# A change to a kernel

A Trainium2 kernel in raw Bass. Each change is traced through the code before it is run; then its result is given, and at the end why.

## The inputs

From the reference program:

~~~python
kernel_name = 'mk_adaln_d2_jaxref_r8_912b45'
~~~

The reference program's inputs, by name, type and shape:

~~~text
L0_attn_x: float32 [2, 2048, 128]
L0_attn_Wq: float32 [128, 128]
L0_attn_Wk: float32 [128, 128]
L0_attn_Wv: float32 [128, 128]
L0_ffn_w_gate: float32 [352, 128]
L0_ffn_w_up: float32 [352, 128]
L0_ffn_w_down: float32 [128, 352]
L0_c: float32 [2, 128]
L0_wmod: float32 [128, 768]
L1_attn_qk: float32 [128, 128]
L1_attn_ov: float32 [128, 128]
L1_ffn_gate_w: float32 [8, 128]
L1_ffn_lb_bias: float32 [8]
L1_ffn_expert_gate_w: float32 [8, 64, 128]
L1_ffn_expert_up_w: float32 [8, 64, 128]
L1_ffn_expert_down_w: float32 [8, 128, 64]
L1_ffn_shared_gate_w: float32 [128, 128]
L1_ffn_shared_up_w: float32 [128, 128]
L1_ffn_shared_down_w: float32 [128, 128]
L1_c: float32 [2, 128]
L1_wmod: float32 [128, 768]
~~~

## The kernel

This version passes the check below. Parts that the changes do not touch are left out, as marked.

~~~python
from contextlib import ExitStack
import concourse.bass as bass
import numpy as np
from concourse import mybir
P = 128
BATCH, SEQ, D = 2, 2048, 128
TILES = SEQ // P
GROUP = 4
GROUPS = TILES // GROUP
BANK = 512
INNER = 352
BLOCK = 16
EXPERTS, EI, SI = 8, 64, 128
PAIRS = EXPERTS // 2
UNITS = PAIRS + 1
K_TILES = -(-INNER // P)
K_SIZE = [min(P, INNER - k * P) for k in range(K_TILES)]
LN_EPS = 1e-5
BIG = 1e30
ROUND = 1.5 * 2.0 ** 22
TIES_DOWN = 1.0 - 2.0 ** -22
EXPONENT = 0x7F800000
# ... lines 23 to 25 left out
AX = mybir.AxisListType
F32, BF16, I32 = mybir.dt.float32, mybir.dt.bfloat16, mybir.dt.int32
# ... lines 28 to 53 left out
FFN_LAG, DOWN_LAG = 6, 8
# ... lines 55 to 99 left out
def build(nc, x, cos, sin, wq, wk, wv, w_gate, w_up, w_down, c0, wmod0, qk, ov, gate_w, lb_bias,
          e_gate, e_up, e_down, s_gate, s_up, s_down, c1, wmod1, out):
    ctx = ExitStack()
    with ctx:
        def sb(name, shape, dt=F32):
            return ctx.enter_context(nc.sbuf_tensor(name, shape, dt))
        def sem(name):
            return ctx.enter_context(nc.semaphore(name))
# ... lines 108 to 110 left out
        RAW = ["c", "wq", "wk", "wv", "gate_w"]
        raw = sb("raw", [P, len(RAW), P])
        RAW_AT = {name: n for n, name in enumerate(RAW)}
# ... lines 114 to 118 left out
        wv_s = sb("wv_s", [P, BATCH, P])
        FP4_W = 2 * K_TILES * P + INNER
        FP4_BLOCKS = FP4_W // BLOCK
        fp4_s = sb("fp4_s", [P, 3, FP4_BLOCKS])
        ov_raw = sb("ov_raw", [P, P])
        wqT, wqrT, wkT, wkrT = (sb(n, [P, P]) for n in ("wqT", "wqrT", "wkT", "wkrT"))
        wv_g = sb("wv_g", [P, BATCH, P])
        qk_sb = sb("qk_sb", [P, P])
        ov_g = sb("ov_g", [P, BATCH, P])
        w_guT = sb("w_guT", [P, 2 * INNER])
        w_dg = sb("w_dg", [P, BATCH, K_TILES, P])
        router_T = sb("router_T", [P, EXPERTS])
        lb_row = sb("lb_row", [P, EXPERTS])
        silu_c = sb("silu_c", [P, 2 * BATCH])
        mod_row = sb("mod_row", [P, BATCH, 2, P])
        ga1_row = sb("ga1_row", [P, BATCH, P])
        COLUMNS = ((0, 0), (0, 1), (1, 0), (1, 1), (1, 3), (1, 4), (1, 5), (0, 2), (0, 5))
        GB1, GA0, GB0 = 6, 7, 8
        mod_col = sb("mod_col", [P, BATCH, len(COLUMNS)])
        ident = sb("ident", [P, P])
        ident_b = sb("ident_b", [P, P], BF16)
        ones = sb("ones", [P, P])
# ... lines 141 to 151 left out
        tick = sb("tick", [P, 1])
# ... lines 153 to 155 left out
        mod_next = sb("mod_next", [P, len(COLUMNS)])
        mod_now = sb("mod_now", [P, len(COLUMNS)])
        hT = sb("hT", [P, SEQ])
        hT_all = sb("hT_all", [P, BATCH * SEQ])
        fp4_raw, fp4_abs = hT_all[:, 0:FP4_W], hT_all[:, FP4_W:2 * FP4_W]
        q_parts, k_parts, h_parts = ([sb(f"{n}_high", [P, SEQ], F32R), sb(f"{n}_low", [P, SEQ], F32R)]
                                     for n in ("q", "k", "h"))
        rope_t = sb("rope_t", [P, 4, BANK])
# ... lines 164 to 171 stand in the diff
        row_max = sb("row_max", [P, 2, GROUP])
        neg_max = sb("neg_max", [P, 2])
        rsum = sb("rsum", [P, 2])
        xq = sb("xq", [P, GROUP * P])
        qa = sb("qa", [P, BANK])
        qp = sb("qp", [P, BANK])
        ha = sb("ha", [P, INNER])
        hp = sb("hp", [P, INNER])
# ... lines 180 to 196 left out
        MOE_DEPTH = 4
        moe_s, moe_y = (probs[:, 0, n * 2 * BANK:(n + 1) * 2 * BANK].rearrange("p (k n) -> p k n", n=BANK)
                        for n in range(2))
        moe_h = probs[:, 1, :].rearrange("p (k n) -> p k n", n=BANK)
        moe_h_parts = [t[:].rearrange("p (k n) -> p k n", n=BANK) for t in k_parts]
        moe_in = q_parts[0][:].rearrange("p (k part n) -> p k part n", part=2, n=BANK)
        moe_w = [t[:, 0:3 * UNITS * P] for t in h_parts]
        DOWN_AT = 2 * UNITS * P
        ps = ctx.enter_context(nc.psum_tensor("ps", [P, 8 * BANK], F32))
# ... lines 206 to 215 stand in the diff
        x_first_loaded = sem("x_first_loaded")
        rope_first_loaded = sem("rope_first_loaded")
        fp4_w_loaded = sem("fp4_w_loaded")
# ... lines 219 to 222 left out
        consts = sem("consts")
        zeroed = sem("zeroed")
        setup_act = sem("setup_act")
        setup_dve = sem("setup_dve")
# ... lines 227 to 232 stand in the diff
        xn0_ready = sem("xn0_ready")
        proj_ready = sem("proj_ready")
        v_proj_ready = sem("v_proj_ready")
        roped = sem("roped")
        q_ready = sem("q_ready")
# ... lines 238 to 247 left out
        copied = sem("copied")
# ... lines 249 to 293 left out
        fp4_at = {"g": 0, "u": K_TILES * P, "d": 2 * K_TILES * P}
        def fp4_rows(name):
# ... lines 296 to 321 stand in the diff
                sp.dma_start(fp4_raw[:, at:at + whole * P].rearrange("p (k h) -> p k h", h=P),
                             w[0:whole * P, :].rearrange("(k p) h -> p k h", p=P)).then_inc(fp4_w_loaded, 16)
                sp.dma_start(fp4_raw[0:INNER - whole * P, at + whole * P:at + (whole + 1) * P],
# ... lines 325 to 335 stand in the diff
                for g in range(EDGE_TILE // GROUP, GROUPS):
                    sp.wait_ge(v_ready, b * 2 * GROUPS + g + 1)
                    if b and g == EDGE_TILE // GROUP:
                        sp.wait_ge(x_attn, (b - 1) * SLOTS + TILES)
                    done = b * (GROUPS - EDGE_TILE // GROUP) + g - EDGE_TILE // GROUP
                    if done:
                        sp.wait_ge(v_edge_loaded, 16 * done)
                    tiles = slice(g * GROUP - EDGE_TILE, (g + 1) * GROUP - EDGE_TILE)
                    sp.dma_start(v_edge[P - 1:P, tiles, :], v_sb[0:1, g * GROUP:(g + 1) * GROUP, :]).then_inc(v_edge_loaded, 16)
            EDGES = BATCH * (GROUPS - EDGE_TILE // GROUP)
            sp.wait_ge(v_edge_loaded, 16 * EDGES)
            sp.wait_ge(x_attn, (BATCH - 1) * SLOTS + TILES)
            for n, (shared, pairs) in enumerate(((s_gate, e_gate), (s_up, e_up), (s_down, e_down))):
# ... lines 349 to 353 left out
                else:
                    sp.dma_start(moe_raw[:, at + 1:at + UNITS, :].rearrange("h q (a i) -> h (q a) i", a=2),
                                 pairs.rearrange("e h i -> h e i")).then_inc(moe_w_loaded, 16)
            for b in range(BATCH):
                for g in range(GROUPS):
                    sp.wait_ge(out_ready, b * GROUPS + g + 1)
                    sp.dma_start(out_view[:, bass.ds(b * TILES + g * GROUP, GROUP), :],
                                 x_sb[:, bass.ds(b * TILES + g * GROUP, GROUP), :]).then_inc(out_stored, 16)
            sp.wait_ge(out_stored, 16 * BATCH * GROUPS)
# ... lines 363 to 368 stand in the diff
                pool.memset(fp4_raw[K_SIZE[-1]:P, at:at + P], 0.0).then_inc(zeroed, 1)
            pool.wait_ge(zeroed, 3)
            pool.memset(mask0[:], 0.0).then_inc(zeroed, 1)
            pool.memset(mask1[:], 0.0).then_inc(zeroed, 1)
            pool.memset(half[:], -0.5).then_inc(zeroed, 1)
            pool.memset(ones[:], 1.0).then_inc(zeroed, 1)
            pool.memset(v_sb[:, :, P:V_W], 1.0).then_inc(zeroed, 1)
            pool.memset(unpick[:], 0.0).then_inc(zeroed, 1)
# ... lines 377 to 384 stand in the diff
                               pattern=[[-1, P]], channel_multiplier=1).then_inc(consts, 1)
            uv = unpick[:].rearrange("p q (a i) -> p q a i", a=2)
            pool.affine_select(out=uv, in_=uv, compare_op=ALU.not_equal, fill=-BIG, base=0,
                               pattern=[[-2, PAIRS], [-1, 2], [0, EI]], channel_multiplier=1).then_inc(consts, 1)
            pool.wait_ge(consts, 4)
            pool.tensor_copy(ident_b[:], ident[:]).then_inc(consts, 1)
# ... lines 391 to 393 left out
            def scale_and_shift(kinds, n):
                rows = slice(0, kinds)
# ... lines 396 to 398 left out
                pool.tensor_scalar(minus_mean[:, rows, :], mv[:, rows, :, 0], -1.0, None, ALU.mult)
                pool.tensor_tensor(rstd[:, rows, :], veps[:, rows, :], half[:, rows, :], ALU.pow).then_inc(rstd_ready[0], 1)
                pool.wait_ge(rstd_ready[0], n)
                pool.tensor_tensor(shift[:, rows, :], minus_mean[:, rows, :], rstd[:, rows, :],
                                   ALU.mult).then_inc(shift_ready, 1)
# ... lines 404 to 415 stand in the diff
                    first = b * TILES + g * GROUP
                    def add_shift(t):
                        pool.wait_ge(h_scaled, first + t + 1)
                        pool.tensor_tensor(tiles[t], tiles[t], mod_row_now[:, 0, :], ALU.add).then_inc(h_shifted, 1)
                    for t in range(GROUP):
                        pool.wait_ge(xn1_ready, first + t + 1)
                        pool.tensor_tensor(tiles[t], tiles[t], mod_row_now[:, 1, :], ALU.mult).then_inc(h_scaled, 1)
# ... lines 423 to 468 left out
                for s in range(SLOTS):
# ... lines 470 to 487 left out
                        scale_and_shift(1 + (at(NORM2_SLOT) is not None), b * 2 * GROUPS + s // GROUP + 1)
                    if at(NORM2_SLOT + 2) is not None:
# ... lines 490 to 515 stand in the diff
                mm.then_inc(turned, 1)
# ... lines 517 to 550 stand in the diff
                start, width = score_chunks(layer, i)[c]
                last = c == len(score_chunks(layer, i)) - 1
                full = width // P * P
                tile = slice(i * P, (i + 1) * P)
                def products(cols, stop):
                    passes = ((0, 0), (0, 1), (1, 0))
                    for n, (q, k) in enumerate(passes):
                        mm = pe.matmul(ps[:, cols], q_parts[q][:, tile], keys[k][:, cols],
                                       start=(n == 0), stop=(stop and n == len(passes) - 1))
                    return mm
                beyond = 2 if width > full else 0
                within = beyond if full < BANK and edge_by_vector(layer, i) else 0
                mm = products(slice(start, start + full + within), not last)
                if last:
                    mm = pe.matmul(ps[:, start + full - P:start + full + within], ident_b[:],
                                   (mask0, mask1)[layer][:, 0:P + within], start=False, stop=True)
                    if beyond > within:
                        alone = slice(start + full, start + full + 2)
                        products(alone, False)
                        mm = pe.matmul(ps[:, alone], ident_b[:], mask0[:, P:P + 2], start=False, stop=True)
                mm.then_inc(scores_ready, 1)
            def project_v_of(batch, g, weights):
                for t in range(GROUP):
                    mm = pe.matmul(bank(UP, t * P, (t + 1) * P), hT[:, (g * GROUP + t) * P:(g * GROUP + t + 1) * P],
                                   weights[:, bass.ds(batch, 1), :].rearrange("p a n -> p (a n)"),
                                   start=True, stop=True)
                mm.then_inc(v_proj_ready, 1)
            def first_values_and_scores(b, batch):
                pe.wait_ge(roped, (b + 1) * 4 * GROUPS + 4)
# ... lines 580 to 587 stand in the diff
                def out_of_bank(key):
                    pe.wait_ge(copied, TURN_AT[b, *key] + 1)
                def turn_group(key):
                    kind, g = key
                    if kind in ("fp4_first", "fp4_rest"):
# ... lines 593 to 595 left out
                        for t in range(*FP4_PARTS[part]):
                            mm = pe.transpose(bank(TURN, t * P, (t + 1) * P), xq[:, t * P:(t + 1) * P], ident[:])
                        mm.then_inc(turned, 1)
# ... lines 599 to 659 left out
                def values(s, c):
# ... lines 661 to 667 left out
                    for k, (j, size) in enumerate(chunks[c]):
                        n = TURNS_BEFORE[layer, i] + c
                        mm = pe.matmul(bank(OUT_AT, 0, V_W), probsT[0:size, n % 4, k * P:(k + 1) * P],
                                       v_sb[0:size, j, :], start=(c == 0 and k == 0),
                                       stop=(c == len(chunks) - 1 and k == len(chunks[c]) - 1))
                    mm.then_inc(pv_done, 1)
                def gate_up(n):
                    g, t = divmod(n, GROUP)
                    if t < 2:
# ... lines 677 to 682 stand in the diff
                    if early_group(s, K0_SLOT) is not None:
                        pe.wait_ge(roped, b * 4 * GROUPS + 4 * early_group(s, K0_SLOT) + 2)
                    if early_group(s, Q0_SLOT) is not None:
                        pe.wait_ge(roped, b * 4 * GROUPS + 4 * early_group(s, Q0_SLOT) + 4)
                    if early_group(s, V0_SLOT) is not None:
                        pe.wait_ge(v_ready, b * 2 * GROUPS + early_group(s, V0_SLOT) + 1)
                    if group_at(n + FFN_LAG, Q1_SLOT) is not None:
                        pe.wait_ge(q_ready, b * Q_READY + 2 * GROUPS + group_at(n + FFN_LAG, Q1_SLOT) + 1)
# ... lines 691 to 694 left out
                def turn_hq(n):
                    pe.wait_ge(hq_ready, b * TILES + n + 1)
                    bank_free(("hq", n))
                    for k, size in enumerate(K_SIZE):
                        mm = pe.transpose(bank(TURN, k * P, (k + 1) * P, size),
                                          hq[:, n % 2, k * P:k * P + size], ident[:])
# ... lines 701 to 712 stand in the diff
                        return
                    pe.wait_ge(gu_used, b * TILES + min(s - FFN_LAG, TILES))
                    if g is not None:
                        pe.matmul(bank(GATE), qk_sb[:], hT[:, g * BANK:(g + 1) * BANK],
# ... lines 717 to 721 left out
                def logits(g):
# ... lines 723 to 725 left out
                    if b + 1 < BATCH and g >= GROUPS - 2:
                        pe.wait_ge(roped, (b + 1) * 4 * GROUPS + 4)
                    if g < 3:
                        pe.wait_ge(v_ready, b * 2 * GROUPS + GROUPS + min(g + 3, GROUPS))
                    for t in range(GROUP):
                        mm = pe.matmul(bank(UP, t * EXPERTS, (t + 1) * EXPERTS), hT_group[:, t * P:(t + 1) * P],
                                       router_T[:], start=True, stop=True)
                    mm.then_inc(logits_ready, 1)
                for s in range(SLOTS):
                    following = len(score_chunks(*divmod(s + 1, TILES))) if s + 1 < SLOTS else 0
# ... lines 736 to 741 stand in the diff
                    project_1(s)
                    for c in range(max(n, following - 1)):
# ... lines 744 to 753 left out
                        if 1 <= c < n:
# ... lines 755 to 760 stand in the diff
                    first_values_and_scores(b, b + 1)
                keep_clock(GATE, 11 if b + 1 < BATCH else 18)
                turn_group(("norm3", GROUPS - 1))
                keep_clock(GATE, 4)
# ... lines 765 to 769 left out
            pe.wait_ge(copied, ALL_TURNS + 1)
            for n in range(3 * UNITS):
                mm = pe.transpose(bank(4 + n // GROUP, n % GROUP * P, (n % GROUP + 1) * P), moe_raw[:, n, :], ident[:])
# ... lines 773 to 833 left out
        @block.scalar
# ... lines 835 to 868 stand in the diff
                act.wait_ge(v_proj_ready, n + 1)
                act.activation(v_sb[:, g * GROUP:(g + 1) * GROUP, 0:P],
                               bank(UP).rearrange("p (t d) -> p t d", d=P), ACT.Copy).then_inc(v_ready, 1)
            def first_exp(b):
                start, width = score_chunks(0, 0)[0]
                act.wait_ge(max_ready, (b + 1) * SLOTS + 1)
                act.activation(probs[:, 0, start:start + width], ps[:, start:start + width], ACT.Exp,
# ... lines 876 to 878 left out
            for b in range(BATCH):
# ... lines 880 to 946 left out
                def copy_probs(s, c):
# ... lines 948 to 954 left out
                    ins = None
                    if full:
                        ins = act.activation(probsT[:, n % 4, 0:full], bank(TURN, 0, full), ACT.Copy)
                    if chunk[-1][1] == 1:
                        ins = act.activation(probsT[0:1, n % 4, full:full + P], bank(TURN, full, full + P, 1),
                                             ACT.Copy)
                    ins.then_inc(copied, 1)
                def round_rope(g, which):
                    act.wait_ge(rope_summed, b * ROPE_SUMS + 2 * (g - 1) + which + 1)
                    act.activation((k_parts, q_parts)[which][0][:, g * BANK:(g + 1) * BANK], rope_t[:, 2 * which, :],
# ... lines 965 to 972 stand in the diff
                    if early_group(s, Q0_SLOT + 1) is not None:
                        round_rope(early_group(s, Q0_SLOT + 1), 1)
                for s in range(SLOTS):
# ... lines 976 to 986 left out
                    for c in range(max(n, turns)):
# ... lines 988 to 993 left out
                        if c + 2 < n:
# ... lines 995 to 1000 stand in the diff
                        normalise_2(group_at(s, NORM2_SLOT + 1))
# ... lines 1002 to 1006 left out
                act.wait_ge(copied, TURN_AT[b, "norm3", GROUPS - 1] + 1)
# ... lines 1008 to 1010 left out
            act.activation(moe_w[0][:, 0:DOWN_AT + P], ps[:, 4 * BANK:4 * BANK + DOWN_AT + P],
                           ACT.Copy).then_inc(moe_w_ready, 1)
# ... lines 1013 to 1016 left out
            for b in range(BATCH):
# ... lines 1018 to 1032 left out
                for n in range(N):
# ... lines 1034 to 1038 left out
                    act.activation(moe_h_parts[0][:, n % MOE_DEPTH, :], moe_h[:, n % MOE_DEPTH, :],
                                   ACT.Copy).then_inc(moe_h_high, 1)
# ... lines 1041 to 1044 left out
        def _(dve):
            steps = [0]
            def link(ins):
# ... lines 1048 to 1061 stand in the diff
                link(dve.scalar_tensor_tensor(out=low, in0=src, scalar=0.0, in1=low, op0=ALU.is_lt, op1=ALU.mult))
                link(dve.tensor_tensor(dst, up, low, ALU.add))
            def send_statistics(kind, kinds, link):
                for n in range(kind, kind + kinds):
                    for k in range(GROUP):
                        ins = dve.bn_aggr(mv[:, n, k, :], bn[:, n, k, :])
                link(ins)
                rows = slice(kind, kind + kinds)
                dve.tensor_scalar(veps[:, rows, :], mv[:, rows, :, 1], LN_EPS, None, ALU.add).then_inc(var_ready[kind // 2], 1)
            def first_tile(batch, t):
                return x_sb[:, bass.ds(batch * TILES + t, 1), :].rearrange("p t d -> p (t d)")
            def first_statistics(batch, g, link):
                for t in range(GROUP):
                    ins = dve.bn_stats(bn[:, 2, t, :], first_tile(batch, g * GROUP + t))
                link(ins)
                send_statistics(2, 1, link)
            def first_normalise(b, batch, g):
                dve.wait_ge(rstd_ready[1], (b + 1) * GROUPS + g + 1)
                for t in range(GROUP):
# ... lines 1081 to 1142 stand in the diff
                def statistics(kind, t):
                    return dve.bn_stats(bn[:, kind, t % GROUP, :], x_tile(t))
                def normalise(kind, n, g):
                    dve.wait_ge(rstd_ready[kind // 2], b * NORM_GROUPS[kind] + n + 1)
                    for t in range(GROUP):
                        ins = dve.tensor_scalar(xn[:, g, t * P:(t + 1) * P], x_tile(g * GROUP + t), mv[:, kind, t, 0:1],
                                                rstd[:, kind, t:t + 1], ALU.subtract, ALU.mult)
                    return ins
                def normalise_in_slot(s):
                    at = lambda first: group_at(s, first + 1)
                    if early_group(s, NORM0_SLOT + 1) is not None:
                        normalise(2, early_group(s, NORM0_SLOT + 1), early_group(s, NORM0_SLOT + 1)).then_inc(xn0_ready, 1)
# ... lines 1155 to 1261 left out
                for s in range(SLOTS):
# ... lines 1263 to 1278 left out
                    if b + 1 < BATCH and s in (NEXT_SLOT - 1, NEXT_SLOT + 1):
                        first_normalise(b, BATCH - 1 - b, int(s > NEXT_SLOT))
                    if ffn_tile(s, FFN_LAG) is not None:
                        quantise_h(s - FFN_LAG)
                    if early_group(s, NORM0_SLOT) is not None:
                        norm_0_statistics(early_group(s, NORM0_SLOT))
# ... lines 1285 to 1290 stand in the diff
                        take_logits(group_at(s, LOGIT_SLOT))
                normalise_in_slot(SLOTS + 1)
# ... lines 1293 to 1295 left out
            def over_experts(t):
                return t.unsqueeze(2).to_broadcast([P, ALL, EXPERTS])
# ... lines 1298 to 1392 left out
    scale = np.float32(D ** -0.25)
# ... lines 1394 to 1411 left out
~~~

## The check

Each version is built for the chip and then run in the instruction-level simulator with its race detector on. The run must end, and the outputs must be finite and agree with the reference within bounds. A version can fail by a data race, a semaphore race, a deadlock, NaN or inf, wrong values, a read of memory that it has not written, or a refusal by the build. The simulator fills memory that was never written with NaN and refuses most reads of bytes that still belong to an earlier tile.

## Change 1, to the kernel above

~~~diff
--- before.py
+++ after.py
@@ -164,8 +164,8 @@
         v_sb = sb("v_sb", [P, TILES, V_W])
         probs = sb("probs", [P, 2, SEQ])
         probsT = sb("probsT", [P, 4, BANK])
-        fp4_q = probs[:, 0, 0:FP4_W]
-        fp4_d = probs[:, 1, 0:BATCH * INNER].rearrange("p (b n) -> p b n", b=BATCH)
+        fp4_q = probs[:, 0, SEQ - FP4_W:SEQ]
+        fp4_d = probs[:, 1, SEQ - BATCH * INNER:SEQ].rearrange("p (b n) -> p b n", b=BATCH)
         silu_cb = probsT[:, 0, :].rearrange("p (n d) -> p n d", d=P)
         wmod_sb = hT_all[:, 2 * FP4_W:2 * FP4_W + 12 * P].rearrange("p (l n) -> p l n", l=2)
         up_t, low_t = hT[:, 2 * BANK:3 * BANK], hT[:, 3 * BANK:4 * BANK]
@@ -206,10 +206,16 @@
         def bank(n, a=0, b=BANK, rows=P):
             return ps[0:rows, n * BANK + a:n * BANK + b]
         TURN, OUT_AT, GATE, UP = 4, 5, 6, 7
+        FIRST_Q_BANKS = (1, 2)
         DOWN = slice(2 * P, 3 * P)
         SUMS = bank(7, 3 * P, 3 * P + 2 * EXPERTS)
         x_loaded = sem("x_loaded")
         c_loaded = sem("c_loaded")
+        wmod_first_loaded = sem("wmod_first_loaded")
+        wmod_loaded = sem("wmod_loaded")
+        wv_loaded = sem("wv_loaded")
+        x_second_loaded = sem("x_second_loaded")
+        x_rest_loaded = sem("x_rest_loaded")
         attn_w_loaded = sem("attn_w_loaded")
         layer1_w_loaded = sem("layer1_w_loaded")
         rope_loaded = sem("rope_loaded")
@@ -227,6 +233,9 @@
         fp4_scaled = sem("fp4_scaled")
         fp4_rounded = sem("fp4_rounded")
         fp4_gated = sem("fp4_gated")
+        fp4_turned = sem("fp4_turned")
+        fp4_ready = sem("fp4_ready")
+        mod_set = sem("mod_set")
         setup_pe = sem("setup_pe")
         dve_step = sem("dve_step")
         xn_ready = sem("xn_ready")
@@ -296,26 +305,25 @@
             return [fp4_q[0:rows, fp4_at[name] + k * P:fp4_at[name] + (k + 1) * P] for k, rows in enumerate(K_SIZE)]
         blocks = lambda t: t.rearrange("p (k e) -> p k e", e=BLOCK)
         fp4_wide = lambda k: fp4_s[:, k, :].unsqueeze(2).to_broadcast([P, FP4_BLOCKS, BLOCK])
-        SETUP_T = [[raw[:, RAW_AT["wq"], :], raw[:, RAW_AT["wk"], :], raw[0:EXPERTS, RAW_AT["gate_w"], :]],
-                   [wv_s[:, b, :] for b in range(BATCH)],
-                   fp4_rows("g"), fp4_rows("u")] + \
+        FP4_T = [fp4_rows("g"), fp4_rows("u")] + \
             [[fp4_d[:, b, k * P:k * P + rows] for k, rows in enumerate(K_SIZE)] for b in range(BATCH)]
+        FP4_BANK = (2, 2, 3, 3)
+        FP4_ROUND_AT = {1: "g", 2: "u", 4: "d"}
+        FP4_TURN_AT = {3: 0, 5: 1, 6: 2, 7: 3}
         block = ctx.enter_context(nc.Block())
         @block.sync
         def _(sp):
             for l, c in enumerate((c0, c1)):
                 sp.dma_start(raw[2 * l:2 * l + 2, RAW_AT["c"], :], c).then_inc(c_loaded, 16)
-            for l, w in enumerate((wmod0, wmod1)):
-                sp.dma_start(wmod_sb[:, l, :], w).then_inc(c_loaded, 16)
-            for name, w in (("wq", wq), ("wk", wk), ("wv", wv)):
-                sp.dma_start(raw[:, RAW_AT[name], :], w).then_inc(attn_w_loaded, 16)
-            sp.dma_start(raw[0:EXPERTS, RAW_AT["gate_w"], :], gate_w).then_inc(attn_w_loaded, 16)
             def load_x(b, t, n, loaded):
                 sp.dma_start(x_sb[:, b * TILES + t:b * TILES + t + n, :], x_view[:, b, t:t + n]).then_inc(loaded, 16)
             def load_rope(a, z, loaded):
                 sp.dma_start(rope_cos[:, a:z], cos[:, a:z]).then_inc(loaded, 16)
                 sp.dma_start(rope_sin[:, a:z], sin[:, a:z]).then_inc(loaded, 16)
-            load_x(0, 0, TILES // 2, x_first_loaded)
+            sp.dma_start(wmod_sb[:, 0, 0:2 * P], wmod0[:, 0:2 * P]).then_inc(wmod_first_loaded, 16)
+            load_x(0, 0, GROUP, x_first_loaded)
+            for name, w in (("wq", wq), ("wk", wk)):
+                sp.dma_start(raw[:, RAW_AT[name], :], w).then_inc(attn_w_loaded, 16)
             whole = INNER // P
             for name, w in (("g", w_gate), ("u", w_up)):
                 at = fp4_at[name]
@@ -325,11 +333,16 @@
                              w[whole * P:, :]).then_inc(fp4_w_loaded, 16)
             sp.dma_start(fp4_raw[:, fp4_at["d"]:], w_down).then_inc(fp4_w_loaded, 16)
             load_rope(0, BANK, rope_first_loaded)
-            load_x(0, TILES // 2, TILES // 2, x_loaded)
+            load_x(0, GROUP, GROUP, x_second_loaded)
+            sp.dma_start(wmod_sb[:, 0, 2 * P:], wmod0[:, 2 * P:]).then_inc(wmod_loaded, 16)
+            sp.dma_start(wmod_sb[:, 1, :], wmod1).then_inc(wmod_loaded, 16)
+            sp.dma_start(raw[:, RAW_AT["wv"], :], wv).then_inc(wv_loaded, 16)
+            sp.dma_start(raw[0:EXPERTS, RAW_AT["gate_w"], :], gate_w).then_inc(wv_loaded, 16)
+            load_rope(BANK, SEQ, rope_loaded)
+            load_x(0, TILES // 2, TILES // 2, x_rest_loaded)
             sp.dma_start(qk_sb[:], qk).then_inc(layer1_w_loaded, 16)
             sp.dma_start(ov_raw[:], ov).then_inc(layer1_w_loaded, 16)
             sp.dma_start(lb_row[:], lb_bias.partition_broadcast(P)).then_inc(layer1_w_loaded, 16)
-            load_rope(BANK, SEQ, rope_loaded)
             load_x(1, 0, TILES, x_loaded)
             sp.wait_ge(edge_zeroed, 1)
             for b in range(BATCH):
@@ -363,6 +376,9 @@
         @block.gpsimd
         def _(pool):
             pool.memset(ident[:], 0.0).then_inc(zeroed, 1)
+            pool.wait_ge(zeroed, 1)
+            pool.affine_select(out=ident[:], in_=ident[:], compare_op=ALU.not_equal, fill=1.0, base=0,
+                               pattern=[[-1, P]], channel_multiplier=1).then_inc(consts, 1)
             for name in ("g", "u"):
                 at = fp4_at[name] + (K_TILES - 1) * P
                 pool.wait_ge(zeroed, 1 + (name == "u"))
@@ -377,8 +393,6 @@
             pool.iota(priority[:], pattern=[[-1, EXPERTS]], base=EXPERTS, channel_multiplier=0,
                       allow_small_or_imprecise_dtypes=True).then_inc(zeroed, 1)
             pool.wait_ge(zeroed, 10)
-            pool.affine_select(out=ident[:], in_=ident[:], compare_op=ALU.not_equal, fill=1.0, base=0,
-                               pattern=[[-1, P]], channel_multiplier=1).then_inc(consts, 1)
             pool.affine_select(out=mask0[:], in_=mask0[:], compare_op=ALU.is_ge, fill=-BIG, base=1,
                                pattern=[[-1, P + 2]], channel_multiplier=1).then_inc(consts, 1)
             pool.affine_select(out=mask1[:], in_=mask1[:], compare_op=ALU.is_ge, fill=-BIG, base=0,
@@ -404,12 +418,18 @@
             first_rsqrt(1)
             first_rsqrt(2)
             pool.memset(v_edge[:], 0.0).then_inc(edge_zeroed, 1)
-            pool.wait_ge(fp4_scaled, 1)
-            pool.tensor_tensor(fp4_q, fp4_q, fp4_abs, ALU.add).then_inc(fp4_rounded, 1)
-            pool.wait_ge(fp4_rounded, 1)
-            pool.tensor_tensor(fp4_q, fp4_q, fp4_abs, ALU.subtract).then_inc(fp4_rounded, 1)
-            pool.wait_ge(fp4_rounded, 2)
-            pool.tensor_tensor(blocks(fp4_q), blocks(fp4_q), fp4_wide(1), ALU.mult).then_inc(fp4_rounded, 1)
+            def fp4_round(name):
+                n = "gud".index(name)
+                a = fp4_at[name]
+                z = a + (INNER if name == "d" else K_TILES * P)
+                q, m = fp4_q[:, a:z], fp4_abs[:, a:z]
+                scales = fp4_s[:, 1, a // BLOCK:z // BLOCK].unsqueeze(2).to_broadcast([P, (z - a) // BLOCK, BLOCK])
+                pool.wait_ge(fp4_scaled, 1)
+                pool.tensor_tensor(q, q, m, ALU.add).then_inc(fp4_rounded, 1)
+                pool.wait_ge(fp4_rounded, 3 * n + 1)
+                pool.tensor_tensor(q, q, m, ALU.subtract).then_inc(fp4_rounded, 1)
+                pool.wait_ge(fp4_rounded, 3 * n + 2)
+                pool.tensor_tensor(blocks(q), blocks(q), scales, ALU.mult).then_inc(fp4_rounded, 1)
             for b in range(BATCH):
                 def modulate_1(g):
                     tiles = [xn[:, g, t * P:(t + 1) * P] for t in range(GROUP)]
@@ -490,26 +510,12 @@
                         keys_low(at(NORM2_SLOT + 2))
                     if at(FP4_SLOT) is not None:
                         xq_scaled(at(FP4_SLOT))
+                    if b == 0 and s in FP4_ROUND_AT:
+                        fp4_round(FP4_ROUND_AT[s])
             pool.wait_ge(logits_ready, BATCH * GROUPS)
             pool.memset(unsel, 0.0).then_inc(unsel_zeroed, 1)
         @block.tensor
         def _(pe):
-            pe.wait_ge(consts, 5)
-            pe.wait_ge(c_loaded, 64)
-            pe.transpose(bank(TURN, 0, 2 * BATCH), raw[0:2 * BATCH, RAW_AT["c"], :],
-                         ident[0:2 * BATCH, 0:2 * BATCH]).then_inc(setup_pe, 1)
-            pe.wait_ge(setup_act, 1)
-            for n, (l, chunk) in enumerate(COLUMNS):
-                mm = pe.matmul(bank(3, 2 * n, 2 * n + 2), wmod_sb[:, l, chunk * P:(chunk + 1) * P],
-                               silu_c[:, 2 * l:2 * l + 2], start=True, stop=True)
-            mm.then_inc(setup_pe, 1)
-            pe.wait_ge(setup_dve, 1)
-            for b in range(BATCH):
-                pe.matmul(bank(b, 0, 2 * P), silu_cb[:, b, :], wmod_sb[:, 0, 3 * P:5 * P], start=True, stop=True)
-            for b in range(BATCH):
-                mm = pe.matmul(bank(2, b * P, (b + 1) * P), silu_cb[:, 2 + b, :], wmod_sb[:, 1, 2 * P:3 * P],
-                               start=True, stop=True)
-            mm.then_inc(setup_pe, 1)
             def turn_normed(g):
                 for t in range(GROUP):
                     mm = pe.transpose(bank(TURN, t * P, (t + 1) * P), xn[:, g, t * P:(t + 1) * P], ident[:])
@@ -517,34 +523,9 @@
             def keep_clock(free_bank, times):
                 for _ in range(times):
                     pe.matmul(bank(free_bank), ident_b[:], unpick[:].rearrange("p q n -> p (q n)"), start=True, stop=True)
-            def project_0(g, which):
-                for dst, w in zip((GATE, UP), ((wkT, wkrT), (wqT, wqrT))[which]):
+            def project_0(g, which, banks=(GATE, UP)):
+                for dst, w in zip(banks, ((wkT, wkrT), (wqT, wqrT))[which]):
                     pe.matmul(bank(dst), w[:], hT[:, g * BANK:(g + 1) * BANK], start=True, stop=True).then_inc(proj_ready, 1)
-            pe.wait_ge(attn_w_loaded, 16 * 4)
-            for n, group in enumerate(SETUP_T):
-                if n == 2:
-                    pe.wait_ge(xn0_ready, 1)
-                    pe.wait_ge(setup_act, 2)
-                    turn_normed(0)
-                    pe.wait_ge(copied, 1)
-                    project_0(0, 0)
-                    keep_clock(3, 46)
-                    pe.wait_ge(roped, 2)
-                    project_0(0, 1)
-                    pe.wait_ge(roped, 4)
-                if n == 1:
-                    pe.wait_ge(setup_dve, 2)
-                if n == 2:
-                    pe.wait_ge(fp4_rounded, 3)
-                if n == 4:
-                    pe.wait_ge(fp4_gated, BATCH)
-                if n >= GROUP:
-                    pe.wait_ge(setup_act, n - GROUP + 2)
-                for k, src in enumerate(group):
-                    mm = pe.transpose(bank(TURN + n % GROUP, k * P, k * P + src.shape[0], src.shape[1]), src,
-                                      ident[0:src.shape[0], 0:src.shape[0]])
-                mm.then_inc(setup_pe, 1)
-            pe.wait_ge(setup_act, 1 + len(SETUP_T))
             def score_products(s, c):
                 layer, i = divmod(s, TILES)
                 keys = (k_parts, h_parts)[layer]
@@ -580,8 +561,50 @@
                 project_v_of(batch, 0, wv_g)
                 pe.wait_ge(q_ready, (b + 1) * Q_READY + 2)
                 score_products(0, 0)
-            pe.wait_ge(setup_dve, 3)
-            first_values_and_scores(-1, 0)
+            def mod_columns(numbers):
+                for n in numbers:
+                    l, chunk = COLUMNS[n]
+                    mm = pe.matmul(bank(3, 2 * n, 2 * n + 2), wmod_sb[:, l, chunk * P:(chunk + 1) * P],
+                                   silu_c[:, 2 * l:2 * l + 2], start=True, stop=True)
+                mm.then_inc(setup_pe, 1)
+            pe.wait_ge(consts, 1)
+            pe.wait_ge(c_loaded, 32)
+            pe.transpose(bank(TURN, 0, 2 * BATCH), raw[0:2 * BATCH, RAW_AT["c"], :],
+                         ident[0:2 * BATCH, 0:2 * BATCH]).then_inc(setup_pe, 1)
+            pe.wait_ge(attn_w_loaded, 32)
+            pe.transpose(bank(OUT_AT, 0, P), raw[:, RAW_AT["wq"], :], ident[:])
+            pe.transpose(bank(OUT_AT, P, 2 * P), raw[:, RAW_AT["wk"], :], ident[:]).then_inc(setup_pe, 1)
+            pe.wait_ge(setup_act, 1)
+            pe.wait_ge(wmod_first_loaded, 16)
+            mod_columns((0, 1))
+            pe.wait_ge(consts, 5)
+            keep_clock(0, 8)
+            pe.wait_ge(xn0_ready, 1)
+            pe.wait_ge(setup_act, 2)
+            turn_normed(0)
+            pe.wait_ge(copied, 1)
+            project_0(0, 0)
+            project_0(0, 1, FIRST_Q_BANKS)
+            pe.wait_ge(wmod_loaded, 32)
+            mod_columns(range(2, len(COLUMNS)))
+            keep_clock(0, 12)
+            pe.wait_ge(q_ready, 2)
+            score_products(0, 0)
+            pe.wait_ge(setup_dve, 2)
+            pe.wait_ge(wv_loaded, 32)
+            for b in range(BATCH):
+                pe.transpose(bank(OUT_AT, b * P, (b + 1) * P), wv_s[:, b, :], ident[:])
+            pe.transpose(bank(OUT_AT, 2 * P, 2 * P + EXPERTS), raw[0:EXPERTS, RAW_AT["gate_w"], :],
+                         ident[0:EXPERTS, 0:EXPERTS]).then_inc(setup_pe, 1)
+            pe.wait_ge(roped, 4)
+            for b in range(BATCH):
+                pe.matmul(bank(1, b * 2 * P, (b + 1) * 2 * P), silu_cb[:, b, :], wmod_sb[:, 0, 3 * P:5 * P], start=True, stop=True)
+            for b in range(BATCH):
+                mm = pe.matmul(bank(2, b * P, (b + 1) * P), silu_cb[:, 2 + b, :], wmod_sb[:, 1, 2 * P:3 * P],
+                               start=True, stop=True)
+            mm.then_inc(setup_pe, 1)
+            pe.wait_ge(setup_act, 3)
+            project_v_of(0, 0, wv_g)
             for b in range(BATCH):
                 def bank_free(key):
                     pe.wait_ge(copied, TURN_AT[b, *key])
@@ -677,6 +700,8 @@
                         out_of_bank((("fp4_first", "fp4_rest")[t], g))
                     if n >= 1:
                         pe.wait_ge(gu_used, b * TILES + n)
+                    if b == 0 and n == 0:
+                        pe.wait_ge(fp4_ready, 2)
                     if v1_group(n + FFN_LAG) is not None:
                         pe.wait_ge(v_ready, b * 2 * GROUPS + GROUPS + v1_group(n + FFN_LAG) + 1)
                     s = n + FFN_LAG
@@ -701,12 +726,25 @@
                     mm.then_inc(turned, 1)
                 def down(n):
                     out_of_bank(("hq", n))
+                    if b == 0 and n == 0:
+                        pe.wait_ge(fp4_ready, 4)
                     outputs_read(n + DOWN_LAG)
                     for k, size in enumerate(K_SIZE):
                         mm = pe.matmul(bank(OUT_AT, DOWN.start, DOWN.stop), hqT[0:size, k * P:(k + 1) * P],
                                        w_dg[0:size, bass.ds(b, 1), k, :].rearrange("p a n -> p (a n)"),
                                        start=(k == 0), stop=(k == K_TILES - 1))
                     mm.then_inc(down_ready, 1)
+                def turn_fp4(n):
+                    if n < BATCH:
+                        pe.wait_ge(fp4_rounded, 3 * (n + 1))
+                    else:
+                        pe.wait_ge(fp4_gated, n - BATCH + 1)
+                    if n % 2:
+                        pe.wait_ge(fp4_ready, n)
+                    for k, src in enumerate(FP4_T[n]):
+                        mm = pe.transpose(bank(FP4_BANK[n], k * P, k * P + src.shape[0], src.shape[1]), src,
+                                          ident[0:src.shape[0], 0:src.shape[0]])
+                    mm.then_inc(fp4_turned, 1)
                 def project_1(s):
                     g, v = group_at(s, Q1_SLOT), v1_group(s)
                     if g is None and v is None:
@@ -736,6 +774,8 @@
                     n = len(turn_chunks(*divmod(s, TILES)))
                     for key in input_turns(b, s):
                         turn_group(key)
+                    if b == 0 and s == GROUP - 1:
+                        pe.wait_ge(setup_dve, 3)
                     if following:
                         scores(s + 1, 0)
                     project_0_in(s)
@@ -755,6 +795,8 @@
                             values(s, c - 1)
                     if group_at(s, LOGIT_SLOT) is not None:
                         logits(group_at(s, LOGIT_SLOT))
+                    if b == 0 and s in FP4_TURN_AT:
+                        turn_fp4(FP4_TURN_AT[s])
                     values(s, n - 1)
                 pe.wait_ge(logits_sum, b * GROUPS + GROUPS - 1)
                 if b + 1 < BATCH:
@@ -835,34 +877,36 @@
         def _(act):
             act.wait_ge(setup_pe, 1)
             act.activation(silu_c[:], bank(TURN, 0, 2 * BATCH), ACT.Silu).then_inc(setup_act, 1)
-            def turned_group(n):
-                act.wait_ge(setup_pe, n + 4)
-                return bank(TURN + n % GROUP)
-            src = turned_group(0)
+            act.wait_ge(setup_pe, 2)
             for n, (plain, rot) in enumerate(((wqT, wqrT), (wkT, wkrT))):
-                cols = src[:, n * P:(n + 1) * P]
+                cols = bank(OUT_AT, n * P, (n + 1) * P)
                 act.activation(plain[:], cols, ACT.Copy)
                 from_pairs, to_pairs = (t.rearrange("p (i two) -> p i two", two=2) for t in (cols, rot[:]))
                 act.activation(to_pairs[:, :, 0], from_pairs[:, :, 1], ACT.Copy, scale=-1.0)
-                act.activation(to_pairs[:, :, 1], from_pairs[:, :, 0], ACT.Copy)
-            act.activation(router_T[:], src[:, 2 * P:2 * P + EXPERTS], ACT.Copy).then_inc(setup_act, 1)
-            act.activation(wv_g[:].rearrange("p b n -> p (b n)"), turned_group(1)[:, 0:BATCH * P],
-                           ACT.Copy).then_inc(setup_act, 1)
+                ins = act.activation(to_pairs[:, :, 1], from_pairs[:, :, 0], ACT.Copy)
+            ins.then_inc(setup_act, 1)
             act.wait_ge(turned, 1)
             act.activation(hT[:, 0:BANK], bank(TURN), ACT.Identity, scale=mod_col[:, 0, 1:2],
                            bias=mod_col[:, 0, 0:1]).then_inc(copied, 1)
-            act.wait_ge(fp4_rounded, 3)
-            for b in range(BATCH):
-                act.activation(fp4_d[:, b, :], fp4_q[:, fp4_at["d"]:], ACT.Copy,
-                               scale=mod_col[:, b, GB0:GB0 + 1]).then_inc(fp4_gated, 1)
-            for n in range(2):
-                act.activation(w_guT[:, n * INNER:(n + 1) * INNER], turned_group(2 + n)[:, 0:INNER],
-                               ACT.Copy).then_inc(setup_act, 1)
-            for b in range(BATCH):
-                src = turned_group(4 + b).rearrange("p (k n) -> p k n", n=P)
-                act.activation(w_dg[:, b, 0:K_TILES - 1, :], src[:, 0:K_TILES - 1, :], ACT.Copy)
-                act.activation(w_dg[0:K_SIZE[-1], b, K_TILES - 1, :], src[0:K_SIZE[-1], K_TILES - 1, :],
-                               ACT.Copy).then_inc(setup_act, 1)
+            act.wait_ge(setup_pe, 5)
+            act.activation(router_T[:], bank(OUT_AT, 2 * P, 2 * P + EXPERTS), ACT.Copy)
+            act.activation(wv_g[:].rearrange("p b n -> p (b n)"), bank(OUT_AT, 0, BATCH * P),
+                           ACT.Copy).then_inc(setup_act, 1)
+            def copy_fp4(n):
+                act.wait_ge(fp4_turned, n + 1)
+                src = bank(FP4_BANK[n])
+                if n < 2:
+                    act.activation(w_guT[:, n * INNER:(n + 1) * INNER], src[:, 0:INNER], ACT.Copy).then_inc(fp4_ready, 1)
+                    return
+                src = src.rearrange("p (k n) -> p k n", n=P)
+                act.activation(w_dg[:, n - 2, 0:K_TILES - 1, :], src[:, 0:K_TILES - 1, :], ACT.Copy)
+                act.activation(w_dg[0:K_SIZE[-1], n - 2, K_TILES - 1, :], src[0:K_SIZE[-1], K_TILES - 1, :],
+                               ACT.Copy).then_inc(fp4_ready, 1)
+            def gate_fp4():
+                act.wait_ge(fp4_rounded, 9)
+                for b in range(BATCH):
+                    act.activation(fp4_d[:, b, :], fp4_q[:, fp4_at["d"]:], ACT.Copy,
+                                   scale=mod_col[:, b, GB0:GB0 + 1]).then_inc(fp4_gated, 1)
             def put_v_at(g, n):
                 if n % (2 * GROUPS) >= GROUPS:
                     act.wait_ge(v_edge_loaded, 16 * (GROUPS - EDGE_TILE // GROUP) * (n // (2 * GROUPS) + 1))
@@ -965,8 +1009,8 @@
                                    ACT.Copy).then_inc(rope_high, 1)
                 act.activation(mod_now[:], mod_col[:, bass.ds(b, 1), :].rearrange("p a n -> p (a n)"), ACT.Copy)
                 act.activation(mod_next[:], mod_col[:, bass.ds(BATCH - 1 - b, 1), :].rearrange("p a n -> p (a n)"),
-                               ACT.Copy).then_inc(setup_act, 1)
-                act.wait_ge(setup_act, b + 1 + 1 + len(SETUP_T))
+                               ACT.Copy).then_inc(mod_set, 1)
+                act.wait_ge(mod_set, b + 1)
                 def round_ropes(s):
                     if early_group(s, K0_SLOT + 1) is not None:
                         round_rope(early_group(s, K0_SLOT + 1), 0)
@@ -995,6 +1039,10 @@
                             exp(s, c + 2)
                         if c == min(1, turns - 1) and group_at(s, NORM1_SLOT + 1) is not None:
                             normalise_1(group_at(s, NORM1_SLOT + 1))
+                    if b == 0 and s in FP4_TURN_AT:
+                        copy_fp4(FP4_TURN_AT[s])
+                        if FP4_TURN_AT[s] == 1:
+                            gate_fp4()
                     if s >= FP4_SLOT:
                         round_ropes(s)
                     if group_at(s, NORM2_SLOT + 1) is not None:
@@ -1048,14 +1096,9 @@
                 steps[0] += 1
                 ins.then_inc(dve_step, 1)
                 dve.wait_ge(dve_step, steps[0])
-            dve.wait_ge(setup_act, 1)
-            dve.wait_ge(zeroed, 10)
-            for n in range(2 * BATCH):
-                last = dve.tensor_scalar(silu_cb[:, n, :], ones[:], silu_c[:, n:n + 1], None, ALU.mult)
-            last.then_inc(setup_dve, 1)
-            def at_least_quarter(dst, src, shape):
+            def at_least_quarter(dst, src, shape, scratch):
                 w = src.shape[-1] * src.shape[-2]
-                up, low = (t[:, 0:w].rearrange(shape, b=BATCH) for t in (up_t, low_t))
+                up, low = (t[:, 0:w].rearrange(shape, b=BATCH) for t in scratch)
                 link(dve.tensor_scalar(up, src, 0.25, None, ALU.max))
                 link(dve.tensor_scalar(low, src, -0.25, None, ALU.min))
                 link(dve.scalar_tensor_tensor(out=up, in0=src, scalar=0.0, in1=up, op0=ALU.is_ge, op1=ALU.mult))
@@ -1081,62 +1124,72 @@
                     ins = dve.tensor_scalar(xn[:, g, t * P:(t + 1) * P], first_tile(batch, g * GROUP + t), mv[:, 2, t, 0:1],
                                             rstd[:, 2, t:t + 1], ALU.subtract, ALU.mult)
                 ins.then_inc(xn0_ready, 1)
-            def first_rotate(b, which, link):
+            def first_rotate(b, which, link, banks=(GATE, UP)):
                 high, low = (t[:, 0:BANK] for t in (k_parts, q_parts)[which])
                 total = rope_t[:, 2 * which, :]
                 for n in range(2):
                     dve.wait_ge(proj_ready, (b + 1) * 5 * GROUPS + 2 * which + n + 1)
-                    dve.tensor_tensor(rope_t[:, 2 * which + n, :], bank((GATE, UP)[n]),
+                    dve.tensor_tensor(rope_t[:, 2 * which + n, :], bank(banks[n]),
                                       (rope_cos, rope_sin)[n][:, 0:BANK], ALU.mult).then_inc(roped, 1)
                 dve.wait_ge(roped, (b + 1) * 4 * GROUPS + 2 * which + 2)
                 link(dve.tensor_tensor(total, total, rope_t[:, 2 * which + 1, :], ALU.add))
                 link(dve.tensor_copy(high, total))
                 dve.tensor_tensor(low, total, high.bitcast(F32), ALU.subtract).then_inc(q_ready, 1)
-            dve.wait_ge(x_first_loaded, 16)
-            first_statistics(0, 0, link)
-            dve.wait_ge(setup_pe, 2)
-            cols = bank(3, 0, 2 * len(COLUMNS)).rearrange("p (n b) -> p b n", b=BATCH)
-            link(dve.tensor_copy(mod_col[:, :, 0:GB1], cols[:, :, 0:GB1]))
-            for n in (1, 3, 5):
-                link(dve.tensor_scalar(mod_col[:, :, n:n + 1], cols[:, :, n:n + 1], 1.0, None, ALU.add))
-            at_least_quarter(mod_col[:, :, GB1:GB0 + 1], cols[:, :, GB1:GB0 + 1], "p (b n) -> p b n")
-            dve.wait_ge(attn_w_loaded, 16 * 4)
-            for b in range(BATCH):
-                last = dve.tensor_scalar(wv_s[:, b, :], raw[:, RAW_AT["wv"], :], mod_col[:, b, GA0:GA0 + 1], None,
-                                         ALU.mult)
-            last.then_inc(setup_dve, 1)
-            first_normalise(-1, 0, 0)
-            dve.wait_ge(xn0_ready, 1)
-            first_statistics(0, 1, link)
-            dve.wait_ge(fp4_w_loaded, 16 * 5)
-            link(dve.tensor_reduce(fp4_s[:, 0, :], blocks(fp4_raw), AX.X, ALU.max, apply_absolute_value=True))
-            link(dve.tensor_scalar(fp4_s[:, 1, :], fp4_s[:, 0, :], 1.0 / 6.0, 1e-12, ALU.mult, ALU.max))
-            link(dve.reciprocal(fp4_s[:, 2, :], fp4_s[:, 1, :]))
-            link(dve.scalar_tensor_tensor(out=blocks(fp4_q), in0=blocks(fp4_raw), scalar=TIES_DOWN, in1=fp4_wide(2),
-                                          op0=ALU.mult, op1=ALU.mult))
-            link(dve.tensor_scalar(fp4_abs.bitcast(I32), fp4_q.bitcast(I32), EXPONENT, None, ALU.bitwise_and))
-            dve.tensor_scalar(fp4_abs, fp4_abs, 1.0, ROUND, ALU.max, ALU.mult).then_inc(fp4_scaled, 1)
-            first_normalise(-1, 0, 1)
-            dve.wait_ge(rope_first_loaded, 32)
-            first_rotate(-1, 0, link)
-            first_rotate(-1, 1, link)
-            dve.wait_ge(setup_pe, 3)
-            rows = ps[:, 0:BATCH * BANK].rearrange("p (b n) -> p b n", b=BATCH)
-            dve.tensor_copy(mod_row[:, :, 0, :], rows[:, :, 0:P])
-            dve.tensor_scalar(mod_row[:, :, 1, :], rows[:, :, P:2 * P], 1.0, None, ALU.add)
-            link(dve.tensor_copy(ga1_row[:], bank(2, 0, BATCH * P).rearrange("p (b n) -> p b n", b=BATCH)))
-            dve.tensor_copy(tick[:], ones[:, 0:1]).then_inc(setup_dve, 1)
-            at_least_quarter(ga1_row[:], ga1_row[:], "p (b n) -> p b n")
-            dve.wait_ge(layer1_w_loaded, 48)
-            link(dve.tensor_tensor(ov_g[:], ov_raw[:].unsqueeze(1).to_broadcast([P, BATCH, P]), ga1_row[:], ALU.mult))
-            dve.wait_ge(rope_loaded, 32)
-            dve.wait_ge(x_loaded, 32)
             def first_maximum(b):
                 start, width = score_chunks(0, 0)[0]
                 dve.wait_ge(scores_ready, (b + 1) * SCORES + 1)
                 dve.tensor_reduce(neg_max[:, 0:1], ps[:, start:start + width], AX.X, ALU.max,
                                   negate=True).then_inc(max_ready, 1)
+            dve.wait_ge(x_first_loaded, 16)
+            first_statistics(0, 0, link)
+            dve.wait_ge(zeroed, 10)
+            dve.wait_ge(fp4_w_loaded, 16 * 5)
+            link(dve.tensor_reduce(fp4_s[:, 0, :], blocks(fp4_raw), AX.X, ALU.max, apply_absolute_value=True))
+            dve.wait_ge(setup_pe, 3)
+            cols = bank(3, 0, 2 * len(COLUMNS)).rearrange("p (n b) -> p b n", b=BATCH)
+            link(dve.tensor_copy(mod_col[:, :, 0:1], cols[:, :, 0:1]))
+            link(dve.tensor_scalar(mod_col[:, :, 1:2], cols[:, :, 1:2], 1.0, None, ALU.add))
+            first_normalise(-1, 0, 0)
+            link(dve.tensor_scalar(fp4_s[:, 1, :], fp4_s[:, 0, :], 1.0 / 6.0, 1e-12, ALU.mult, ALU.max))
+            link(dve.reciprocal(fp4_s[:, 2, :], fp4_s[:, 1, :]))
+            link(dve.scalar_tensor_tensor(out=blocks(fp4_q), in0=blocks(fp4_raw), scalar=TIES_DOWN, in1=fp4_wide(2),
+                                          op0=ALU.mult, op1=ALU.mult))
+            dve.wait_ge(xn0_ready, 1)
+            dve.wait_ge(x_second_loaded, 16)
+            first_statistics(0, 1, link)
+            dve.wait_ge(rope_first_loaded, 32)
+            first_rotate(-1, 0, link)
+            first_rotate(-1, 1, link, FIRST_Q_BANKS)
+            dve.wait_ge(setup_pe, 4)
+            link(dve.tensor_copy(mod_col[:, :, 2:GB1], cols[:, :, 2:GB1]))
+            for n in (3, 5):
+                link(dve.tensor_scalar(mod_col[:, :, n:n + 1], cols[:, :, n:n + 1], 1.0, None, ALU.add))
+            at_least_quarter(mod_col[:, :, GB1:GB0 + 1], cols[:, :, GB1:GB0 + 1], "p (b n) -> p b n", (up_t, low_t))
+            for n in range(2 * BATCH):
+                last = dve.tensor_scalar(silu_cb[:, n, :], ones[:], silu_c[:, n:n + 1], None, ALU.mult)
+            last.then_inc(setup_dve, 1)
+            dve.wait_ge(wv_loaded, 16 * 2)
+            for b in range(BATCH):
+                last = dve.tensor_scalar(wv_s[:, b, :], raw[:, RAW_AT["wv"], :], mod_col[:, b, GA0:GA0 + 1], None,
+                                         ALU.mult)
+            last.then_inc(setup_dve, 1)
             first_maximum(-1)
+            first_normalise(-1, 0, 1)
+            link(dve.tensor_scalar(fp4_abs.bitcast(I32), fp4_q.bitcast(I32), EXPONENT, None, ALU.bitwise_and))
+            dve.tensor_scalar(fp4_abs, fp4_abs, 1.0, ROUND, ALU.max, ALU.mult).then_inc(fp4_scaled, 1)
+            dve.wait_ge(setup_pe, 6)
+            rows = bank(1).rearrange("p (b n) -> p b n", b=BATCH)
+            dve.tensor_copy(mod_row[:, :, 0, :], rows[:, :, 0:P])
+            dve.tensor_scalar(mod_row[:, :, 1, :], rows[:, :, P:2 * P], 1.0, None, ALU.add)
+            link(dve.tensor_copy(ga1_row[:], bank(2, 0, BATCH * P).rearrange("p (b n) -> p b n", b=BATCH)))
+            dve.tensor_copy(tick[:], ones[:, 0:1]).then_inc(setup_dve, 1)
+            dve.wait_ge(rope_loaded, 32)
+            dve.wait_ge(x_rest_loaded, 16)
+            def layer1_gate():
+                at_least_quarter(ga1_row[:], ga1_row[:], "p (b n) -> p b n", (qa, qp))
+                dve.wait_ge(layer1_w_loaded, 48)
+                link(dve.tensor_tensor(ov_g[:], ov_raw[:].unsqueeze(1).to_broadcast([P, BATCH, P]), ga1_row[:], ALU.mult))
+                dve.wait_ge(x_loaded, 16)
             for b in range(BATCH):
                 def x_tile(t, n=1):
                     return x_sb[:, bass.ds(b * TILES + t, n), :].rearrange("p t d -> p (t d)")
@@ -1285,6 +1338,8 @@
                     if b + 1 < BATCH and s in (NEXT_SLOT - 2, NEXT_SLOT):
                         first_statistics(BATCH - 1 - b, int(s == NEXT_SLOT), link)
                     finish(s)
+                    if b == 0 and s == 2:
+                        layer1_gate()
                     if group_at(s, FP4_SLOT) is not None:
                         fp4_input(group_at(s, FP4_SLOT))
                     if group_at(s, LOGIT_SLOT) is not None:
~~~

### Trace

1. The hunks, in order.
- `fp4_q` moves to `probs[:,0,928:2048]` (FP4_W = 768+352 = 1120), `fp4_d` to `probs[:,1,1344:2048]`.
- `FIRST_Q_BANKS = (1, 2)`; eight new semaphores.
- `SETUP_T` becomes `FP4_T`: banks (2,2,3,3), rounds in slots 1,2,4, turns in slots 3,5,6,7.
- SP: loads are split and reordered; `c_loaded` 32, `attn_w_loaded` 32, `wmod_loaded` 32, `wv_loaded` 32, `x_loaded` 16.
- Pool: the `ident` select moves first; rounding is split into `fp4_round`.
- PE: new setup on banks 0,1,2,3,4,5,6,7; `turn_fp4`; waits on `fp4_ready`, `setup_dve`.
- ACT: setup reordered; `copy_fp4`, `gate_fp4`, `mod_set`.
- DVE: setup reordered; `layer1_gate` in slot 2 with scratch `qa`, `qp`.

2. DMA counts. Does each wait equal the full total of its semaphore? `c_loaded` 2×16 = 32, `attn_w_loaded` 32, `wmod_first_loaded` 16, `wmod_loaded` 32, `wv_loaded` 32, `fp4_w_loaded` 80, each x semaphore 16. All match. The x loads cover tiles 0–3, 4–7, 8–15 and batch 1. `mod_columns((0, 1))` reads `wmod_sb[:,0,0:256]`, exactly the first piece.

3. Pool constants. `zeroed` runs 1 (ident), 2, 3, then to 10. `consts` runs ident 1, mask0 2, mask1 3, unpick 4, `ident_b` 5. PE uses only `ident` after `consts >= 1`; `keep_clock` and the mask matmul come after `pe.wait_ge(consts, 5)`.

4. Setup counts and cycles. `setup_pe`: c turn 1, wq/wk 2, columns 3, columns 4, wv/router 5, rows 6. `setup_act`: silu 1, rotations 2, `wv_g` 3. `setup_dve`: `silu_cb` 1, `wv_s` 2, `tick` 3. The chain: DVE `xn0_ready` 1 → PE turn → ACT `copied` 1 → `proj_ready` 1..4 and `setup_pe` 4 → DVE `q_ready` 2 → `scores_ready` 1. DVE posts `setup_dve` 2 before `first_maximum`, so PE reaches `setup_pe` 5 and 6, then ACT gives `setup_act` 3. No cycle forms.

5. Setup PSUM banks. The Trainium skill, "PSUM — Partial Sum Buffer", states that two engines on one bank and quadrant collide even at disjoint columns, so each bank is checked whole.
- Bank 3: DVE reads columns 0:4 after `setup_pe` 3 with `link`s, then increments `xn0_ready`. Can PE write columns 4:18 during that read? PE passes `pe.wait_ge(xn0_ready, 1)` first.
- Bank 5: ACT's reads end at `setup_act` 2, which PE waits for before the second transposes; `setup_act` 3 precedes the loop.
- Banks 1, 2: Q projections are read by `first_rotate`; `pe.wait_ge(roped, 4)` precedes the `silu_cb` matmuls. The same wait frees bank 7 for `project_v_of`.
- Bank 0: both `keep_clock` calls precede `score_products(0, 0)`; the Trainium skill, "TensorE: Matmul & The Clock Gate", states matmuls start and finish in program order.
- Bank 4: `silu_c` is read out by `setup_act` 1, before `turn_normed(0)`.

6. Removed waits. DVE lost `wait_ge(setup_act, 1)` before reading `silu_c`. PE waits `setup_act` 1 before `setup_pe` 3, and DVE waits `setup_pe` 3, so the order is carried. ACT copies all nine columns of `mod_col` into `mod_now`: the linked DVE writes precede `setup_dve` 2, which precedes `setup_pe` 5, which ACT waits for. The same chain puts the `up_t`/`low_t` scratch in `hT[:,1024:]` before ACT's loop. `silu_cb` aliases `probsT[:,0]`; PE reads it before any loop turn that `copy_probs` can follow. `fp4_raw`'s memset and `ones` are covered by `dve.wait_ge(zeroed, 10)`.

7. `fp4_round`. Columns and blocks: g 0:384 (0:24), u 384:768 (24:48), d 768:1120 (48:70). `fp4_rounded` runs 1–3, 4–6, 7–9, and the waits 3n+1, 3n+2 give 1,2 / 4,5 / 7,8. `turn_fp4(0)` waits 3, `turn_fp4(1)` waits 6, `gate_fp4` waits 9. Writers of `fp4_q` and `fp4_abs` are covered by `fp4_scaled` 1.

8. Aliasing with `probs`. Do the exps reach the fp4 data early? `first_exp` writes plane 0, columns 0:129. Layer 0 tile i has at most (i+1)·128+2 columns: slot 6 gives 898 < 928. The first width past 928 is slot 7 (1025), long after `copy_fp4(0)` waited `fp4_turned` 1 in ACT slot 3. The u part (1312:1696) is reached in slot 10, after `copy_fp4(1)`. The d part (1696 on) is reached in slot 13 or later; it is read in ACT slot 5. `fp4_d` (1344 on) is reached from slot 11, after `copy_fp4(3)` in slot 7 waited `fp4_turned` 4. Each overlap lies behind an ACT wait.

9. Fp4 turns in banks 2 and 3. Slot 3 writes bank 2, last read by DVE's linked `ga1_row` copy; `pe.wait_ge(setup_dve, 3)` at s = 3 precedes it. Slot 5 waits `fp4_ready` 1, slot 7 waits `fp4_ready` 3. Slot 6 writes bank 3, whose DVE reads ended before `setup_dve` 2. `fp4_gated` 1 and 2 gate n = 2 and 3. Shapes equal those of the old `SETUP_T` entries, at most 384 columns.

10. Scores meeting those banks. Tile 3 has `full` = 512 and `alone` = 512:514, which is bank 1, issued in slot 2, before the `setup_dve` wait of slot 3. Can it meet DVE's `mod_row` reads? It overwrites columns that exp of slot 2 reads, and that exp needs a `max_ready` from DVE's loop, which stands after the linked copy. The waits of `scores` are left out. Tile 7 reaches 1024:1026 in bank 2 in PE slot 6, against `copy_fp4(1)` at the end of ACT slot 5. `gate_up(0)` waits `fp4_ready` 2 in slot 6, and slot 6's exps may stand after the copy; the lines that place both are left out. Bank 3 is first reached by tile 11.

11. Loop cycles. `gate_up(0)` (slot 6) needs `fp4_ready` 2 from ACT slot 5, which needs PE slot 5. `down(0)` (`DOWN_LAG` 8) needs 4 from ACT slot 7, which needs PE slot 7. `gate_fp4` in slot 5 needs Pool's slot 4. Every printed wait points to an earlier or equal slot whose producer comes first. Pool's other slot waits are left out.

12. `layer1_gate`. `w` = 256 fits `qa` and `qp` (512 wide); all five steps are linked. It runs in slot 2, and `qk_sb`, `ov_g`, `lb_row` and batch 1's x are first used in slot 14 or later. The value of `FP4_SLOT`, which also touches `qa`/`qp`, is left out. `mod_set` waits `b + 1`, one increment per batch.

13. Weighing. No printed line gives a certain fault: counts agree, no cycle appears, and the arithmetic is unchanged. The riskiest new access is `turn_fp4` in score bank 2, closed before by `pe.wait_ge(setup_dve, 3)` and `pe.wait_ge(fp4_ready, n)`; its release to tile 7's edge columns rests on `fp4_ready` 2 or the exp order. A data race there is the possible failure; the version is expected to pass.

Verdict before the run: it passes the check (chance of passing: 70 in 100).

### Result

The version failed with a data race.

~~~text
RaceCondition: Serialization hazard (Pool instruction with Q7 core 6 writing SBUF partitions 96-111 then Pool instruction with Q7 core 0 writing SBUF partitions 96-111): the earlier instruction is Pool instruction #7 and engine Pool is only synchronized with Pool instructions through #5 when the current instruction issues; two Q7 cores both reading, or both writing, the same 16 SBUF partitions at the same time can corrupt data and hang the Pool engine (seen on trn2 hardware). Make the Pool engine wait for the earlier instruction's completion before it issues the current one.
Earlier instruction:
I-119 :  PL TensorScalarAffineSelect out=[dt.float32@ident_set:[[128, 128], [1, 128]]] in=[R[Pool_val_1065353216_120], dt.float32@ident_set:[[128, 128], [1, 128]]] base=0 pattern=[[-1, 128]] channel_multiplier=1 compare_op=AluOpType.not_equal fill_value=nan  update:S[consts]++1
Current instruction:
I-123 :  PL Memset wait:S[zeroed]>=1 out=[dt.float32@hT_all_set+393472:[[4096, 32], [1, 128]]] mode=Const constant=0  update:S[zeroed]++1
~~~

## Trying a fix

The message names two Pool instructions. The earlier, #7, is the `affine_select` on `ident`, which updates `consts`; it covers 128 partitions, so its core 6 writes 96-111. The current one is the memset of `fp4_raw` for "g". It starts at partition `K_SIZE[-1]` = 352 - 256 = 96, and cores count from that start, so its core 0 writes 96-111. Its `pool.wait_ge(zeroed, 1)` is met by the `ident` memset alone, and Pool is synchronized only through #5. Change 1 moved the select ahead of this memset; before, it stood after `zeroed` 10. The repair can wait for the select's own count, `consts` 1, before the loop. One wait there covers both memsets and keeps `ident` early. The "u" memset waits `zeroed` 2 and the full-height memsets wait `zeroed` 3, so no other printed pair needs it.

~~~diff
--- before.py
+++ after.py
@@ -380,4 +380,5 @@
             pool.affine_select(out=ident[:], in_=ident[:], compare_op=ALU.not_equal, fill=1.0, base=0,
                                pattern=[[-1, P]], channel_multiplier=1).then_inc(consts, 1)
+            pool.wait_ge(consts, 1)
             for name in ("g", "u"):
                 at = fp4_at[name] + (K_TILES - 1) * P
~~~

The select gives `consts` its first increment, so Pool issues the first `fp4_raw` memset only once all its cores have finished. No count changes and no cycle arises, since the select needs only `zeroed` 1. Later `consts` increments stay ordered after the one that PE's early wait counts. The remaining risk is a second fault hidden by this early stop, most likely in the score banks or slot timing that rest on left-out lines. Chance of passing: 75 in 100.

The patched version passed the check.

The run confirms that `pool.wait_ge(consts, 1)` removes the reported hazard, and the check found no second fault behind it; the patched version was not run on a chip. The patch cures the fault: the Q7 cores may no longer work on the select and the "g" memset at once, which is all that it gives up. `ident` is still built early. The printed code shows no other place to mend.

## Why change 1 failed

The rule comes from the message: two Q7 cores must not both read, or both write, the same 16 partitions at the same time, whatever the tensors. The Trainium skill, "GPSIMD Engine Reference", states that consecutive Pool instructions are no barrier between cores. Before the change the `ident` memset directly preceded the loop, so the wait on `zeroed` ordered that pair. This kernel on a chip: not run.

The trace in hindsight. Step 3 went wrong. It counted "`zeroed` runs 1 (ident), 2, 3, then to 10" and checked PE's waits on `consts`, but never looked at the select's next neighbour on Pool. The printed code hinted at the need: `pool.wait_ge(zeroed, 1 + (name == "u"))` and `pool.wait_ge(zeroed, 3)` fence the memsets that start at partition 96 from full-height memsets of unrelated tensors, while the six memsets that follow, all from partition 0, have no waits between them. The moved select sits inside that fence but increments another semaphore.

Step 13's "No printed line gives a certain fault" is therefore false. The counts of steps 2, 3 and 7 recount correctly. The race suspected at `turn_fp4` in bank 2 concerns lines that the patched version keeps, and the simulator reported none there.

To carry over. When a compute instruction is moved on the Pool queue, look for nearby ones that start at another partition, so that different cores both read, or both write, the same 16 partitions. Check that the later of the two waits for the completion of the earlier one, directly or through a chain of waits, even if the tensors differ. An existing wait whose value was already reached before the earlier instruction issued does not order the two.
